# A change to a kernel

A Trainium2 kernel in Tile. Each change is traced through the code before it is run; then its result is given, and at the end why.

## The reference

~~~python
import numpy as np
import jax
import jax.numpy as jnp
def _softmax(x, axis=-1):
    return jax.nn.softmax(x, axis=axis)
def _gelu(x):
    return jax.nn.gelu(x, approximate=True)
def _silu(x):
    return jax.nn.silu(x)
def _sigmoid(x):
    return jax.nn.sigmoid(x)
def _layernorm(x, axis=-1, eps=1e-05):
    m = jnp.mean(x, axis=axis, keepdims=True)
    v = jnp.var(x, axis=axis, keepdims=True)
    return (x - m) / jnp.sqrt(v + eps)
def _scatter_add(tgt, idx, src, axis=0):
    return tgt.at[idx].add(src)
def _segment_sum(src, seg, n):
    return jax.ops.segment_sum(src, seg, n)
kernel_name = 'mk_cond_resid_d1_seqx_r2_c37050'
def setup_inputs(seed: int=0):
    np.random.seed(seed)
    _w = jnp.asarray
    def _rec_inputs():
        import jax
        import jax.numpy as jnp
        _rk = jax.random.key(seed)
        x = 7.22e-05 + 1 * jax.random.normal(jax.random.fold_in(_rk, 1), (8, 512, 1024), jnp.float32)
        _lenS = 512 - jax.random.randint(jax.random.fold_in(_rk, 7), (8,), 0, max(1, 512 // 4) + 1, jnp.int32)
        _lenS2 = 512 - jax.random.randint(jax.random.fold_in(_rk, 8), (8,), 0, max(1, 512 // 4) + 1, jnp.int32)
        cond_2048 = jax.random.bernoulli(jax.random.fold_in(_rk, 11), 0.5063, (8, 1024)).astype(jnp.float32)
        return (x, cond_2048)
    x, cond_2048 = _rec_inputs()
    def _L0_cond_setup():
        import jax, jax.numpy as jnp
        import numpy as np
        NH = 8
        NEG = -1e+30
        key = jax.random.key(seed)
        k1, k2, k3, k4 = jax.random.split(key, 4)
        B, D, T = (4, 512, 1024)
        x = jax.random.normal(k1, (B, D, T), dtype=jnp.float32)
        mask = jax.random.randint(k2, (B, T), 0, 2).astype(jnp.float32)
        lim = float(np.sqrt(6.0 / (D + D)))
        Wq = jax.random.uniform(k3, (D, D), dtype=jnp.float32, minval=-lim, maxval=lim)
        Wo = jax.random.uniform(k4, (D, D), dtype=jnp.float32, minval=-lim, maxval=lim)
        return {'x': x, 'mask': mask, 'Wq': Wq, 'Wo': Wo}
    _L0_cond_all = _L0_cond_setup()
    _L0_cond_in = {k: v for k, v in _L0_cond_all.items() if k in ('Wq', 'Wo')}
    del _L0_cond_all
    return {'x': x, 'cond_2048': cond_2048, 'L0_cond_Wq': _L0_cond_in['Wq'], 'L0_cond_Wo': _L0_cond_in['Wo']}
def reference(x, cond_2048, L0_cond_Wq, L0_cond_Wo):
    import jax
    import jax.numpy as jnp
    def _L0_cond_ref(x, mask, Wq, Wo):
        import jax, jax.numpy as jnp
        import numpy as np
        NH = 8
        NEG = -1e+30
        B, D, T = x.shape
        dk = D // NH
        scale = 1.0 / jnp.sqrt(jnp.asarray(dk, x.dtype))
        xt = jnp.transpose(x, (0, 2, 1))
        q = xt @ Wq.T
        qh = q.reshape(B, T, NH, dk).transpose(0, 2, 1, 3)
        scores = scale * jnp.einsum('bhqd,bhkd->bhqk', qh, qh)
        cmask = mask[:, None, None, :]
        rmask = mask[:, None, :, None]
        logits = (scores * cmask + (1.0 - cmask) * NEG) * rmask
        attn = jax.nn.softmax(logits, axis=-1)
        ctx = jnp.einsum('bhqk,bhkd->bhqd', attn, qh)
        ctx = ctx.transpose(0, 2, 1, 3).reshape(B, T, D)
        out = ctx @ Wo.T
        return jnp.transpose(out, (0, 2, 1))
    x = x + _L0_cond_ref(x, cond_2048, L0_cond_Wq, L0_cond_Wo)
    return x
_drawn_inputs = setup_inputs
def setup_inputs(seed=0):
    import zlib
    import numpy as np
    out = dict(_drawn_inputs(seed))
    spreads = {}
    factors = {}
    for name, (base, spread) in spreads.items():
        noise = np.random.default_rng([zlib.crc32(name.encode()), seed]).standard_normal(out[name].shape)
        drawn = base * np.exp(spread * noise) if base else spread * noise
        out[name] = jnp.asarray(drawn.astype(out[name].dtype))
    for name, factor in factors.items():
        out[name] = (out[name] * factor).astype(out[name].dtype)
    return out
~~~

## The kernel

This version passes the check below. Parts that the changes do not touch are left out, as marked.

~~~python
import math
from collections import defaultdict, deque
from contextlib import ExitStack
import concourse.bass as bass
import concourse.tile as tile
from concourse import mybir
from concourse.masks import make_identity
from concourse._compat import with_exitstack
F32 = mybir.dt.float32
I32 = mybir.dt.int32
AF = mybir.ActivationFunctionType
ALU = mybir.AluOpType
AX = mybir.AxisListType
PSUM = bass.MemoryType.PSUM
DRAM = bass.MemoryType.DRAM
NH = 8
NEG = -1e30
BIG = 3.0e38
Q = 32
SHORT = 544
LONG = 576
TINY = 1e-26
@with_exitstack
def attention_of_all_tokens(ctx, tc, x, mask, out, ident, wqT, woT):
    nc = tc.nc
    B, D, T = x.shape
    P = 128
    DK = D // NH
    SCALE = 1.0 / math.sqrt(DK)
    ND = D // P
    NT = T // P
    NB = 512
    NN = T // NB
    G = NB // P
    A = P // Q
    sb = ctx.enter_context(tc.tile_pool(name="gsb", bufs=2))
    ps = ctx.enter_context(tc.tile_pool(name="gps", bufs=2, space=PSUM))
    dr = ctx.enter_context(tc.tile_pool(name="gdr", bufs=2, space=DRAM))
    def bank(name):
        return ps.tile([P, NB], F32, tag="t", name=name, bufs=4)
    xs, cqs, ncs, npens = {}, {}, {}, {}
    def load_batch(b):
        xs[b] = []
        for c in range(ND):
            xt = sb.tile([P, T], F32, tag="x", name=f"x_{b}_{c}", bufs=ND)
            nc.sync.dma_start(xt, x[b, c * P : (c + 1) * P, :])
            xs[b].append(xt)
    def load_mask(b):
        cq = sb.tile([P, NT], F32, tag="cq", name=f"cq_{b}")
        with nc.allow_non_contiguous_dma(reason="a column of the mask"):
            nc.sync.dma_start(cq, mask[b].rearrange("(t p) -> p t", p=P))
        n = sb.tile([P, NB], F32, tag="nc", name=f"nc_{b}")
# ... lines 53 to 58 left out
        npen = sb.tile([P, T], F32, tag="npen", name=f"npen_{b}")
# ... lines 60 to 63 left out
    def prep_tasks(b, pr):
        nm = f"{b}_{pr}"
        qT = sb.tile([P, T], F32, tag="qT", name=f"qT_{nm}", bufs=1)
        def project(n):
# ... lines 68 to 80 left out
            for h in range(2):
                rows = slice(h * DK, (h + 1) * DK)
                q2 = sb.tile([P, T], F32, tag="q2", name=f"q2_{nm}_{h}", bufs=3)
# ... lines 84 to 86 left out
                k2 = sb.tile([P, NB], F32, tag="k2", name=f"k2_{nm}_{h}", bufs=3)
                nc.gpsimd.tensor_tensor(k2, q2[:, 0:NB], ncs[b], ALU.mult)
                q2s[b, pr, h], k2s[b, pr, h] = q2, k2
        def values():
            v = sb.tile([P, T], F32, tag="v", name=f"v_{nm}", bufs=1)
            nc.vector.transpose(
                v.rearrange("p (j b) -> p b j", j=Q), qT.rearrange("p (b j) -> p b j", j=Q)
            )
            vds[b, pr] = dr.tile([P, T], F32, tag="vd", name=f"vd_{nm}", bufs=3)
            nc.sync.dma_start(vds[b, pr], v)
        return [lambda n=n: project(n) for n in range(NN)] + [values]
    vds = {}
    def spread(b, pr, h):
        if (b, pr) not in vds:
            return
        v4 = sb.tile([P, DK, T // Q], F32, tag="v4", name=f"v4_{b}_{pr}_{h}", bufs=2)
        for a in range(A):
            nc.sync.dma_start(
                v4[a * Q : (a + 1) * Q, :, :].rearrange("i (d j) b -> i d (j b)", d=2),
                vds[b, pr][h * DK : (h + 1) * DK, :].rearrange("(d i) n -> i d n", i=Q),
            )
        v4s[b, pr, h] = v4
    es, rs, sums, ris, tes, rbs, cTs, avs = {}, {}, {}, {}, {}, {}, {}, {}
    def scores(u):
# ... lines 111 to 113 left out
        s = ps.tile([P, T], F32, tag="s", name=f"s_{nm}")
# ... lines 115 to 123 left out
        if c == 0:
            sums[b, pr, h] = sb.tile([P, NT], F32, tag="sum", name=f"sum_{nm}")
            rs[b, pr, h] = sb.tile([P, T // Q, NT, Q], F32, tag="r", name=f"r_{nm}")
        e = sb.tile([P, T], F32, tag="e", name=f"e_{nm}", bufs=3)
        least = sb.tile([P, 1], F32, tag="least", name=f"least_{nm}", bufs=4)
# ... lines 129 to 135 left out
    def turn(u):
        b, pr, h, c = u
        nc.vector.transpose(
            rs[b, pr, h][:, :, c, :], es.pop(u).rearrange("p (b j) -> p b j", j=Q)
        )
    def invert(head):
        ris[head] = sb.tile([P, NT], F32, tag="ri", name="ri_%d_%d_%d" % head)
        nc.vector.reciprocal(ris[head], sums.pop(head))
    def shares(head):
# ... lines 145 to 149 left out
        rt = sb.tile([NT, P], F32, tag="rt", name=f"rt_{nm}")
        nc.scalar.copy(rt, pt[:NT, :P])
        row = dr.tile([NT, P], F32, tag="row", name=f"row_{nm}")
        nc.sync.dma_start(row, rt)
        if h == 0:
            rbs[b, pr] = sb.tile([P, T], F32, tag="rb", name=f"rb_{nm}", bufs=1)
# ... lines 156 to 159 left out
    def attend(head, part):
# ... lines 161 to 180 left out
        if h == 0:
            tes[b, pr] = [
                sb.tile([P, NT, A, Q], F32, tag=f"te{m}", name=f"te{m}_{nm}", bufs=1)
                for m in range(2)
            ]
            cTs[b, pr] = [
                sb.tile([P, NB], F32, tag="cT", name=f"cT_{nm}_{n}", bufs=10) for n in range(NN)
# ... lines 188 to 205 left out
        if h == 1 and pr == ND - 1:
            outs.extend(lambda ec=ec, n=n: output(b, ec, n) for n in range(NN) for ec in range(ND))
    def output(b, ec, n):
        nm = f"{b}_{ec}_{n}"
        cols = slice(n * NB, (n + 1) * NB)
        xr = sb.tile([P, NB], F32, tag="xr", name=f"xr_{nm}")
# ... lines 212 to 221 left out
        o = sb.tile([P, NB], F32, tag="o", name=f"o_{nm}")
# ... lines 223 to 228 left out
    with tc.manual_schedule():
# ... lines 230 to 236 left out
        for i in range(len(heads) + 1):
            head = heads[i] if i < len(heads) else None
            before = heads[i - 1] if i else None
            if head:
                b, pr, h = head
                if h == 0:
                    nxt = order.index((b, pr)) + 1
                    if nxt < len(order):
                        preps.extend(prep_tasks(*order[nxt]))
                elif pr == ND - 2 and b + 1 < B:
                    load_batch(b + 1)
# ... lines 248 to 270 left out
def attention_of_kept_tokens(ctx, tc, x, mask, wq, wo, out, ident, wqT, woT, verdict, flag):
    nc = tc.nc
    B, D, T = x.shape
    P = 128
    DK = D // NH
    SCALE = 1.0 / math.sqrt(DK)
    ND = D // P
    NT = T // P
    NB = 512
    NN = T // NB
    G = NB // P
    A = P // Q
    NQ = 4
    NC = -(-LONG // P)
    LAST = NC - 1
    LP = LAST * P
    W = NC * P
    assert LP < SHORT < LONG == LP + DK and DK == P // 2
    NK = KH = END = 0
    sizes, places = [], []
    heads = [slice(h * DK, (h + 1) * DK) for h in range(2)]
    def fit_to(n):
        nonlocal NK, KH, END
        NK, KH, END = n, n // 2, n - LP
        assert DK % END == 0
        sizes[:] = [P] * LAST + [END]
        places[:] = [slice(END + c * P, END + (c + 1) * P) for c in range(LAST)] + [slice(0, END)]
    sb = ctx.enter_context(tc.tile_pool(name="fsb", bufs=2))
    ps = ctx.enter_context(tc.tile_pool(name="fps", bufs=2, space=PSUM))
    dr = ctx.enter_context(tc.tile_pool(name="fdr", bufs=2, space=DRAM))
    keep = ctx.enter_context(tc.tile_pool(name="keep", bufs=1))
    quadrant = keep.tile([P, A], F32, name="quadrant")
    within = keep.tile([P, Q], F32, name="within")
    key = keep.tile([P, NC], F32, name="key")
    kept = keep.tile([P, B], F32, name="kept")
    origin = keep.tile([P, B, NT], I32, name="origin")
    placed = keep.tile([P, B, NT], F32, name="placed")
    block_origin = keep.tile([P, B, NT], I32, name="block_origin")
    pads = keep.tile([P, B, NC], F32, name="pads")
    pens = keep.tile([P, B, NC], F32, name="pens")
    blanks = keep.tile([P, B, NC], F32, name="blanks")
    low = keep.tile([P, 2, LAST], F32, name="low")
    lowest = keep.tile([P, DK], F32, name="lowest")
    sums = [keep.tile([P, 2, NC], F32, name=f"sums_{i}") for i in range(2)]
    ris = [keep.tile([P, Q], F32, name=f"ris_{i}") for i in range(2)]
    homes = [keep.tile([B * NT, P], F32, name=f"home_{i}") for i in range(2)]
    seen = {}
    ranks = dr.tile([B * NT, P], F32, name="ranks", bufs=1)
    rows_of_x = [dr.tile([T + 1, D], F32, name=f"xd_{b}", bufs=1) for b in range(B)]
    def bank(name, tag="t"):
        return ps.tile([P, NB], F32, tag=tag, name=name, bufs=2)
# ... lines 322 to 324 left out
    def load_again(b, r):
        if r == 0:
            xs[b] = []
        xs[b].append(sb.tile([P, ND, NB], F32, tag="x", name=f"xe_{b}_{r}", bufs=NN))
        nc.sync.dma_start(
            xs[b][r], x[b, :, r * NB : (r + 1) * NB].rearrange("(d p) t -> p d t", d=ND)
        )
    def load_piece(b, r, queue=None):
        features = x[b].rearrange("(a d f) t -> d a f t", a=A, d=ND)
        if r == 0:
            xs[b] = []
        xs[b].append(sb.tile([P, ND, NB], F32, tag="x", name=f"x_{b}_{r}", bufs=NN))
        for d in range(ND):
            (queue or nc.sync).dma_start(
                xs[b][r][:, d, :], features[d][..., r * NB : (r + 1) * NB]
            )
    def turn_first(i):
        r, at = divmod(i * P, NB)
        pt = bank(f"xt_0_{i}", ("t", "av")[i % 2])
        for d in range(ND):
            nc.tensor.transpose(pt[:, d * P : (d + 1) * P], xs[0][r][:, d, at : at + P], ident)
        tag = "oc" if i < NC else "xin"
        xt = sb.tile([P, D], F32, tag=tag, name=f"xt_0_{i}", bufs=NC)
        nc.scalar.copy(
            xt.rearrange("p (a d f) -> p a d f", a=A, d=ND),
            pt.rearrange("p (d a f) -> p a d f", d=ND, a=A),
        )
        nc.gpsimd.dma_start(rows_of_x[0][i * P : (i + 1) * P, :], xt)
    def mean_first():
        xbars[0] = keep.tile([P, ND, NN], F32, name="xbar_0")
        for r in range(NN):
            nc.vector.tensor_reduce(xbars[0][:, :, r], xs[0][r], axis=AX.X, op=ALU.add)
    def turn(b, i):
        n = T // NQ
        r, at = divmod(i * n, NB)
        xt = sb.tile([P, n // Q, P], F32, tag="xt", name=f"xt_{b}_{i}", bufs=2)
# ... lines 361 to 364 left out
        def store():
            for a in range(A):
                to = rows_of_x[b][i * n : (i + 1) * n, a * P : (a + 1) * P]
                nc.sync.dma_start(
                    to.rearrange("(k t) c -> t k c", t=Q), xt[a * Q : (a + 1) * Q, :, :]
                )
        stores[1].append(store)
    def end_rows(b):
        nc.gpsimd.dma_start(rows_of_x[b][T : T + 1, :], seen["zero"])
    def add_features(b, i):
        r, d = divmod(i, ND)
        if i == 0:
            xbars[b] = sb.tile([P, ND, NN], F32, tag="xbar", name=f"xbar_{b}")
        junk = sb.tile([P, NB], F32, tag="junka", name=f"junka_{b}_{i}", bufs=1)
        nc.scalar.activation(junk, xs[b][r][:, d, :], AF.Copy, accum_out=xbars[b][:, d, r : r + 1])
    def mean_of(b):
        total = sb.tile([P, ND], F32, tag="total", name=f"total_{b}")
        nc.vector.tensor_tensor(total, xbars[b][:, :, 0], xbars[b][:, :, 1], ALU.add)
        xmeans[b] = sb.tile([P, ND, A], F32, tag="mean", name=f"mean_{b}")
        nc.vector.tensor_tensor(
            xmeans[b],
            total.unsqueeze(2).to_broadcast([P, ND, A]),
            quadrant.unsqueeze(1).to_broadcast([P, ND, A]),
            ALU.mult,
        )
    def place_ranks(b):
        rank = sb.tile([P, T], F32, tag="rank", name=f"rank_{b}", bufs=1)
        found = sb.tile([P, NC], F32, tag="found", name=f"found_{b}")
        if b:
            source = sb.tile([P, NC], I32, tag="source", name=f"source_{b}")
        else:
            source = keep.tile([P, NC], I32, name="source_0")
        searches[b] = rank, found, source
    def load_ranks(b, queue=None):
        place_ranks(b)
        (queue or nc.sync).dma_start(
            searches[b][0],
            ranks[b * NT : (b + 1) * NT, :].rearrange("c p -> (c p)").partition_broadcast(P),
        )
    def search(b, i):
        rank, found, source = searches[b]
        junk = sb.tile([P, T], F32, tag="junk", name=f"junk_{b}_{i}", bufs=1)
        col = slice(i, i + 1)
        n = T - i * P
        nc.vector.tensor_scalar(
            junk[:, :n], rank[:, i * P :], key[:, col], 0.0, ALU.is_le, ALU.add, accum_out=found[:, col]
        )
        nc.vector.tensor_scalar(source[:, col], found[:, col], float(i * P), None, ALU.add)
    def gather(b, i):
        n = sizes[i]
        if i == 0:
            xins[b] = []
        xin = sb.tile([P, D], F32, tag="xin", name=f"xin_{b}_{i}", bufs=NC)
        nc.gpsimd.indirect_dma_start(
            out=xin[:n, :],
            out_offset=None,
            in_=rows_of_x[b],
            in_offset=bass.IndirectOffsetOnAxis(ap=searches[b][2][:n, i : i + 1], axis=0),
        )
        xins[b].append(xin)
    def collect(b, i, tag="t", copy=None):
        n = sizes[i]
        xin = xins[b][i]
        pt = bank(f"xc_{b}_{i}", tag)
        for d in range(ND):
            nc.tensor.transpose(
                pt[:, d * n : (d + 1) * n], xin[:n, d * P : (d + 1) * P], ident[:n, :n]
            )
        (copy or nc.vector.tensor_copy)(
            xcs[b][:, :, i * P : i * P + n],
            pt[:, : ND * n].rearrange("p (d n) -> p d n", d=ND),
        )
    def put_mean(b):
        xcs[b] = sb.tile([P, ND, NK + 1], F32, tag="xc", name=f"xc_{b}", bufs=2)
        pm = bank(f"mean_{b}")
        for d in range(ND):
            nc.tensor.matmul(
                pm[d * Q : (d + 1) * Q, :A], within, xmeans[b][:, d, :], start=True, stop=True
            )
        nc.vector.tensor_scalar(xcs[b][:, :, NK], pm[:, :A], 1.0 / T, None, ALU.mult)
    qTs, qms, vs, tops, biases, shares = {}, {}, {}, {}, {}, {}
    def project(pair, hf):
        b, pr = pair
        nm = f"{b}_{pr}"
        if hf == 0:
            qTs[pair] = sb.tile([P, W], F32, tag="qT", name=f"qT_{nm}", bufs=2)
# ... lines 451 to 462 left out
        if hf == 1:
# ... lines 464 to 467 left out
            qms[pair] = sb.tile([P, 1], F32, tag="qm", name=f"qm_{nm}", bufs=4)
            nc.vector.tensor_copy(qms[pair], pq[:, KH : KH + 1])
    def turn_values(pair, last):
        nm = "%d_%d" % pair
        qT = qTs[pair]
        if not last:
            vs[pair] = sb.tile([P, NC, P], F32, tag="v", name=f"v_{nm}", bufs=2)
# ... lines 475 to 485 left out
    def square(pair):
        sq = sb.tile([P, NC, P], F32, tag="sq", name="sq_%d_%d" % pair, bufs=1)
        nc.scalar.activation(sq, vs[pair], AF.Square)
        return sq
    def top_of(pair, sq):
        nm = "%d_%d" % pair
        lengths = sb.tile([P, 2 * NC], F32, tag="len", name=f"len_{nm}")
        nc.vector.tensor_reduce(
            lengths,
            sq.rearrange("p c (h d) -> p (c h) d", h=2),
            axis=AX.X,
            op=ALU.add,
        )
        tops[pair] = sb.tile([P, 1], F32, tag="top", name=f"top_{nm}")
        nc.vector.tensor_reduce(tops[pair], lengths, axis=AX.X, op=ALU.max)
    def bias_of(pair):
        b, pr = pair
        nm = f"{b}_{pr}"
        pt = bank(f"top_{nm}")
        nc.tensor.transpose(pt[:, :P], tops.pop(pair).to_broadcast([P, P]), ident)
        m = sb.tile([P, 1], F32, tag="m", name=f"m_{nm}")
        note(nc.vector.tensor_reduce(m, pt[:, :P], axis=AX.X, op=ALU.max))
        nc.vector.tensor_scalar(m, m, -SCALE, None, ALU.mult)
        biases[pair] = sb.tile([P, NC], F32, tag="bias", name=f"bias_{nm}")
        nc.vector.tensor_scalar(biases[pair], pens[:, b, :], m, None, ALU.add)
    def blank_share(pair):
        b, pr = pair
        nm = f"{b}_{pr}"
        share = sb.tile([P, NC], F32, tag="share", name=f"share_{nm}")
        nc.scalar.activation(share, biases[pair], AF.Exp)
        nc.vector.tensor_tensor(share, share, blanks[:, b, :], ALU.mult)
        nc.vector.tensor_tensor(share, pads[:, b, :], share, ALU.subtract)
        shares[pair] = share
# ... lines 519 to 521 left out
    def note(read):
        reader[0] = reader[0] or read.ins.name
    def scores(pair, c):
        qT, nm = qTs[pair], "%d_%d_%d" % (*pair, c)
        acc = sums[pair[1] % 2]
        if c < LAST:
            e = sb.tile([P, 2, 2, KH], F32, tag="e", name=f"e_{nm}", bufs=4)
            s = [ps.tile([P, 2, NB], F32, tag="s", name=f"s_{nm}_{h}") for h in range(2)]
# ... lines 530 to 542 left out
        else:
            e = sb.tile([P, 2, KH], F32, tag="el", name=f"el_{nm}")
            s = ps.tile([P, 2, NB], F32, tag="s", name=f"s_{nm}")
# ... lines 546 to 566 left out
    def weigh(pair, c, cross):
# ... lines 568 to 572 left out
        for r in range(2):
            rows = slice(r * DK, (r + 1) * DK)
            hf = r ^ cross
            for h in range(2):
# ... lines 577 to 583 left out
                if reader[1]:
                    tc.add_manual_dep(mm.ins, reader[1], behind, reason="other row tiles' banks")
                    reader[1] = None
    def weigh_behind(pair, before, c):
        cross = c in (2, 4)
        reader[1], reader[0] = reader[0], None
        if c == 0:
            if before:
                weigh(before, LAST - 1, cross)
                weigh(before, LAST, cross)
            return
        if c > 1:
            weigh(pair, c - 2, cross)
        weigh(pair, c - 1, cross)
    def place_contexts(pair):
        cTs[pair] = sb.tile([P, NK], F32, tag="cT", name="cT_%d_%d" % pair, bufs=2 * ND)
        return cTs[pair]
    def end_values(pair):
        cT = place_contexts(pair)
        for hf, av in enumerate(avs.pop(pair)):
            nc.scalar.copy(cT[:, hf * KH : (hf + 1) * KH], av[:, :KH])
    def end_values_last(pair):
        cT = place_contexts(pair)
        for hf, av in enumerate(avs.pop(pair)):
            cols = slice(hf * KH, (hf + 1) * KH)
            nc.vector.tensor_tensor(cT[:, cols], av[:, :KH], rbs[pair][:, cols], ALU.mult)
        nc.vector.tensor_copy(cT[:, NK - 1 : NK], qms.pop(pair))
    def spread(pair, inv):
        rb = rbs[pair] = sb.tile([P, W], F32, tag="rb", name="rb_%d_%d" % pair)
# ... lines 613 to 624 left out
    def inverses(pair):
        b, pr = pair
        acc, ri = sums[pr % 2], ris[pr % 2]
        nc.vector.tensor_tensor(
            acc, acc, shares.pop(pair).unsqueeze(1).to_broadcast([P, 2, NC]), ALU.add
        )
        nc.vector.tensor_tensor(low, low, acc[:, :, :LAST], ALU.min)
        nc.vector.tensor_scalar(acc[:, :, :LAST], acc[:, :, :LAST], TINY, None, ALU.max)
        inv = ri[:, : 2 * NC].rearrange("p (h c) -> p h c", h=2)
        nc.vector.reciprocal(inv[:, :, :LAST], acc[:, :, :LAST])
        nc.vector.tensor_copy(inv[:, :, LAST], acc[:, :, LAST])
        return inv
    def invert(pair):
# ... lines 638 to 640 left out
        rt = sb.tile([P, Q], F32, tag="rt", name=f"rt_{b}_{pr}")
        nc.vector.transpose(rt, ri)
        row = dr.tile([2, NC, A, Q], F32, tag="row", name=f"row_{b}_{pr}")
# ... lines 644 to 647 left out
        rb = sb.tile([P, W], F32, tag="rb", name=f"rb_{b}_{pr}")
# ... lines 649 to 654 left out
    def sum_last(pair):
        rb = rbs[pair]
        end = rb[:, LP : LP + DK]
        nc.vector.tensor_tensor(end, end, rb[:, LP + DK : W], ALU.add)
        nc.vector.tensor_tensor(lowest, lowest, end, ALU.min)
        nc.vector.tensor_scalar(end, end, TINY, None, ALU.max)
        nc.vector.reciprocal(end, end)
    def contexts(pair):
        sum_last(pair)
        cT, rb = cTs[pair], rbs.pop(pair)
        nc.vector.tensor_tensor(cT, cT, rb[:, :NK], ALU.mult)
        nc.vector.tensor_copy(cT[:, NK - 1 : NK], qms.pop(pair))
    ods, gs, wholes, pos = {}, {}, {}, {}
    def place_outputs(b):
        if b not in ods:
            ods[b] = dr.tile([NK, D], F32, tag="od", name=f"od_{b}")
        return ods[b]
    def output(b, i, k, of=2):
# ... lines 673 to 690 left out
        oc = sb.tile([P, D], F32, tag="oc", name=f"oc_{b}_{i}", bufs=NC)
# ... lines 692 to 695 left out
    def begin_output(b, i):
# ... lines 697 to 706 left out
        pa = sb.tile([P, D], F32, tag="xin", name=f"pa_{b}_{i}", bufs=NC)
        note(nc.scalar.copy(pa[:n, :], po[:n, :]))
        partials[i] = pa
    def end_output(b, i, tag):
        n = sizes[i]
        od = place_outputs(b)
        po = bank(f"po_{b}_{i}", tag)
        nc.tensor.matmul(
            po[:n, :],
            cTs[b, ND - 1][:, i * P : i * P + n],
            woT[:, ND - 1, :],
            start=True,
            stop=True,
        )
        oc = sb.tile([P, D], F32, tag="oc", name=f"oc_{b}_{i}", bufs=NC)
        nc.vector.tensor_tensor(oc[:n, :], po[:n, :], partials[i][:n, :], ALU.add)
        nc.sync.dma_start(od[places[i], :], oc[:n, :])
    def place_blocks():
        for a in range(A):
            for j in range(A):
                nc.vector.tensor_copy(
                    block_origin[a * Q : (a + 1) * Q, :, j::A],
                    placed[j * Q : (j + 1) * Q, :, a * (NT // A) : (a + 1) * (NT // A)],
                )
    def in_blocks(t):
        return t.rearrange("(k f) (a n) -> a f k n", f=Q, a=A)
    def load_rows(b, i):
        g = sb.tile([P, D], F32, tag="g", name=f"g_{b}_{i}", bufs=NT)
        rows = rows_of_x[b][:T, :].rearrange("(a n) c -> a n c", a=A)
        nc.sync.dma_start(g, rows[:, i * Q : (i + 1) * Q, :])
        gs[b, i] = g
    def finish_blocks(b, i):
        if i == 0:
            wholes[b] = sb.tile([P, D // Q, T // A], F32, tag="whole", name=f"whole_{b}", bufs=1)
        whole = wholes[b]
        nc.vector.transpose(
            whole[:, :, i * Q : (i + 1) * Q], gs.pop((b, i)).rearrange("p (k f) -> p k f", f=Q)
        )
        n = NT if b + 3 < B else G
        if (i + 1) % n == 0:
            cols = slice((i + 1 - n) * Q, (i + 1) * Q)
            def store():
                for a in range(A):
                    nc.sync.dma_start(
                        in_blocks(out[b])[a][:, :, cols], whole[a * Q : (a + 1) * Q, :, cols]
                    )
            stores[0].append(store)
    def fetch_last(b):
        for i in range(NT):
            tag, bufs = ("xin", NC) if i < NC else ("g", NT)
            g = sb.tile([P, D], F32, tag=tag, name=f"g_{b}_{i}", bufs=bufs)
            rows = min(NK, END + (i + 1) * P)
            nc.gpsimd.indirect_dma_start(
                out=g,
                out_offset=None,
                in_=ods[b][0:rows, :],
                in_offset=bass.IndirectOffsetOnAxis(ap=origin[:, b, i : i + 1], axis=0),
            )
            gs[b, i] = g
    def fetch(b, i):
        nc.gpsimd.indirect_dma_start(
            out=gs[b, i],
            out_offset=None,
            in_=ods[b],
            in_offset=bass.IndirectOffsetOnAxis(ap=block_origin[:, b, i : i + 1], axis=0),
            compute_op=ALU.add,
        )
    def finish_tokens(b, i):
        r, at = divmod(i * P, NB)
        xr = xs[b][r][:, :, at : at + P]
        pt = bank(f"o_{b}_{i}", ("t", "av")[i % 2])
        for d in range(ND):
            cols = slice(d * P, (d + 1) * P)
            nc.tensor.transpose(pt[:, cols], gs[b, i][:, cols], ident)
        nc.vector.tensor_tensor(xr, pt.rearrange("p (d t) -> p d t", d=ND), xr, ALU.add)
        nc.scalar.dma_start(
            out[b, :, i * P : (i + 1) * P].rearrange("(d p) t -> p d t", d=ND), xr
        )
    def issue_stores():
        for store in stores[1]:
            store()
        stores[1] = stores[0]
        stores[0] = []
    pairs = [(b, pr) for b in range(B) for pr in range(ND)]
    def load_weights(w, nm, queue=None):
        ws = []
        for e in range(ND):
            t = sb.tile([P, D], F32, tag="g", name=f"{nm}_{e}", bufs=NT)
            (queue or nc.sync).dma_start(t, w[e * P : (e + 1) * P, :])
            ws.append(t)
        return ws
    def turn_weights(wT, nm, d, tag="t"):
        pt = bank(f"{nm}_t{d}", tag)
        for e in range(ND):
            nc.tensor.transpose(
                pt[:, e * P : (e + 1) * P], weights[nm][e][:, d * P : (d + 1) * P], ident
            )
        nc.scalar.copy(wT[:, d, :], pt)
    def early():
        BC = B * NT
        mrow = keep.tile([BC, P], F32, name="mrow")
        nc.sync.dma_start(mrow, mask.rearrange("b (c p) -> (b c) p", p=P))
        for r in range(NN):
            load_piece(0, r)
        make_identity(nc, ident)
        ones = keep.tile([P, P], F32, name="ones")
        nc.gpsimd.memset(ones, 1.0)
        upto = keep.tile([P, P], F32, name="upto")
        before = keep.tile([BC, B, NT], F32, name="before")
        same = keep.tile([BC, B], F32, name="same")
        def where(t, src, pattern, op, base, mult):
            nc.gpsimd.affine_select(
                t, src, pattern=pattern, compare_op=op, fill=0.0, base=base, channel_multiplier=mult
            )
        where(upto, ones, [[1, P]], ALU.is_ge, 0, -1)
        where(same, ones[:BC, :B], [[-NT, B]], ALU.is_ge, 0, 1)
        where(same, same, [[NT, B]], ALU.is_ge, NT - 1, -1)
        nc.gpsimd.tensor_copy(before, same.unsqueeze(2).to_broadcast([BC, B, NT]))
        where(before, before, [[NT, B], [1, NT]], ALU.is_gt, 0, -1)
        nc.gpsimd.iota(
            key, pattern=[[P, NC]], base=0, channel_multiplier=1, allow_small_or_imprecise_dtypes=True
        )
        for ri in ris:
            nc.gpsimd.memset(ri, 1.0)
        nc.vector.tensor_reduce(
            quadrant, ident.rearrange("p (a f) -> p a f", a=A), axis=AX.X, op=ALU.add
        )
        nc.vector.tensor_reduce(
            within, ident.rearrange("p (a f) -> p f a", a=A), axis=AX.X, op=ALU.add
        )
        totals = keep.tile([BC, 2], F32, name="totals")
        spread = keep.tile([BC, 2, P], F32, name="spread")
        odd = keep.tile([BC, P], F32, name="odd")
        nc.vector.tensor_reduce(totals[:, 0:1], mrow, axis=AX.X, op=ALU.add)
        nc.vector.tensor_tensor(odd, mrow, mrow, ALU.mult)
        nc.vector.tensor_tensor(odd, odd, mrow, ALU.not_equal)
        nc.vector.tensor_reduce(totals[:, 1:2], odd, axis=AX.X, op=ALU.add)
        nc.vector.tensor_copy(spread, totals.unsqueeze(2).to_broadcast([BC, 2, P]))
        pt = bank("mcol_t")
        nc.tensor.transpose(pt[:, :BC], mrow, ident[:BC, :BC])
        mcol = keep.tile([P, BC], F32, name="mcol")
        nc.scalar.copy(mcol, pt[:, :BC])
        pr = bank("rank_t")
        nc.tensor.matmul(pr[:BC, :P], mcol, upto, start=True, stop=False)
        nc.tensor.matmul(
            pr[:BC, :P], before.rearrange("p b c -> p (b c)"), spread[:, 0, :], start=False, stop=True
        )
        pk = bank("kept_t", "av")
        nc.tensor.matmul(pk[:, 0:B], spread[:, 0, :], same, start=True, stop=True)
        nc.tensor.matmul(pk[:, B : B + 1], spread[:, 1, :], ones[:BC, 0:1], start=True, stop=True)
        rank = keep.tile([BC, P], F32, name="rank_row")
        nc.scalar.copy(rank, pr[:BC, :P])
        nc.gpsimd.dma_start(ranks, rank)
        seen["mrow"], seen["rank"] = mrow, rank
        nc.vector.tensor_copy(kept, pk[:, 0:B])
        most = keep.tile([P, 2], F32, name="most")
        nc.vector.tensor_scalar(most[:, 1:2], pk[:, B : B + 1], float(T), None, ALU.mult)
        place_ranks(0)
        for r in range(NN):
            pt = bank(f"rank_{r}")
            for i in range(G):
                chunk = r * G + i
                nc.tensor.matmul(
                    pt[:, i * P : (i + 1) * P],
                    ident[:BC, chunk : chunk + 1].to_broadcast([BC, P]),
                    rank,
                    start=True,
                    stop=True,
                )
            nc.scalar.copy(searches[0][0][:, r * NB : (r + 1) * NB], pt)
        for i in range(NT):
            turn_first(i)
        nc.vector.tensor_scalar(key[DK:P, LAST:NC], key[DK:P, LAST:NC], float(-DK), None, ALU.add)
        nc.vector.tensor_reduce(most[:, 0:1], kept, axis=AX.X, op=ALU.max)
        nc.vector.tensor_tensor(most[:, 0:1], most[:, 0:1], most[:, 1:2], ALU.add)
        nc.vector.tensor_scalar(verdict, most[:, 0:1], float(2 * T), None, ALU.min)
        nc.vector.memset(low, 1.0)
        nc.vector.memset(lowest, 1.0)
        nc.vector.memset(flag, 1)
        seen["zero"] = keep.tile([1, D], F32, name="zero")
        nc.vector.memset(seen["zero"], 0.0)
        for b in range(2):
            end_rows(b)
        for b in range(B):
            nc.vector.tensor_scalar(pads[:, b, :], key, kept[:, b : b + 1], None, ALU.is_ge)
        nc.vector.tensor_scalar(pens, pads, NEG, None, ALU.mult)
        for i in range(NC):
            search(0, i)
        mean_first()
    def count_blanks():
        for c in range(LAST):
            nc.vector.tensor_scalar(blanks[:, :, c], kept, -1.0, float(NK), ALU.mult, ALU.add)
        nc.vector.tensor_scalar(
            blanks[:DK, :, LAST], kept[:DK, :], -1.0, float(KH), ALU.mult, ALU.add
        )
        nc.vector.tensor_scalar(blanks[:DK, :, LAST], blanks[:DK, :, LAST], 0.0, None, ALU.max)
        nc.vector.tensor_scalar(
            blanks[DK:P, :, LAST], kept[DK:P, :], -1.0, float(NK), ALU.mult, ALU.add
        )
        nc.vector.tensor_scalar(
            blanks[DK:P, :, LAST], blanks[DK:P, :, LAST], float(KH), None, ALU.min
        )
    def place_all():
        BC = B * NT
        mrow, rank = seen["mrow"], seen["rank"]
        home, wrap = homes
        nc.vector.tensor_scalar(home, rank, float(-NK), None, ALU.add)
        nc.vector.tensor_tensor(home, home, mrow, ALU.mult)
        nc.vector.tensor_scalar(home, home, float(NK - 1 + END), None, ALU.add)
        nc.vector.tensor_scalar(wrap, home, float(NK), float(-NK), ALU.is_ge, ALU.mult)
        nc.vector.tensor_tensor(home, home, wrap, ALU.add)
    def turn_places():
        BC = B * NT
        pt = bank("home_t")
        nc.tensor.transpose(pt[:, :BC], homes[0], ident[:BC, :BC])
        nc.vector.tensor_copy(placed, pt[:, :BC].rearrange("p (b c) -> p b c", c=NT))
        nc.vector.tensor_copy(origin, placed)
    def plan():
        todo = defaultdict(list)
        held = {}
        def put(b, pr, c, task, *args, rank=0):
            todo[b, pr, c].append((rank, task, args))
        def squares(pair):
            turn_values(pair, True)
            held[pair] = square(pair)
        def bias_and_share(pair):
            bias_of(pair)
            blank_share(pair)
        for p, (b, pr) in enumerate(pairs[:-1]):
            ahead = pairs[p + 1]
            put(b, pr, 0, project, ahead, 0, rank=5)
            put(b, pr, 1, project, ahead, 1, rank=5)
            put(b, pr, 2, turn_values, ahead, False, rank=5)
            put(b, pr, 3, squares, ahead, rank=5)
            put(b, pr, 4, lambda pair: top_of(pair, held.pop(pair)), ahead, rank=0)
            put(b, pr, 4, bias_and_share, ahead, rank=4)
        for n in range(1, B):
            if n == 1:
                turns = [(0, 0, 2), (0, 0, 4), (0, 1, 0), (0, 1, 1)]
                finds = [(0, 1, 2), (0, 1, 3), (0, 1, 4), (0, 2, 0), (0, 2, 1)]
                feats = [(0, 0, 2)] * 2 + [(0, 0, 3)] * 2 + [(0, 0, 4)] * 2 + [(0, 1, 0), (0, 1, 1)]
                takes = finds
                means, mean = (0, 1, 3), (0, 2, 2)
                turned = [(0, 2, 2), (0, 2, 3), (0, 2, 3), (0, 2, 4), (0, 2, 4)]
            else:
                b = n - 2
                if n == 2:
                    loads = [(0, 1, 3), (0, 1, 4)]
                    turns = [(0, 2, 2), (0, 2, 4), (0, 3, 1), (0, 3, 2)]
                    feats = [(0, 2, 3)] * 2 + [(0, 2, 4)] * 2
                    feats += [(0, 3, 0), (0, 3, 1), (0, 3, 2), (0, 3, 4)]
                else:
                    loads = [(b, 0, 1), (b, 0, 2)]
                    turns = [(b, 1, 1), (b, 2, 1), (b, 3, 1), (b, 3, 2)]
                    feats = [(b, 1, 1), (b, 1, 2), (b, 1, 4), (b, 2, 1), (b, 2, 2), (b, 2, 4)]
                    feats += [(b, 3, 2), (b, 3, 4)]
                for r in range(NN):
                    put(*loads[r], load_piece, n, r)
                put(b, 2, 0, load_ranks, n)
                finds = takes = [(b + 1, 0, i) for i in range(NC)]
                means, mean = (b + 1, 0, 1), (b + 1, 0, 2)
                turned = [(b + 1, 1, 2), (b + 1, 1, 2), (b + 1, 2, 2), (b + 1, 2, 2), (b + 1, 2, 0)]
            for i in range(NQ):
                put(*turns[i], turn, n, i, rank=1)
            for i in range(NN * ND):
                put(*feats[i], add_features, n, i, rank=1)
            for i in range(NC):
                put(*finds[i], search, n, i)
                put(*takes[i], gather, n, i, rank=2)
                put(*turned[i], collect, n, i, rank=6)
            put(*means, mean_of, n)
            put(*mean, put_mean, n, rank=5.5)
        for b in range(B - 1):
            nxt = b + 1
            if b < B - 3:
                for i in range(LAST - 1):
                    put(nxt, i + 1, 3, output, b, i, 0, rank=6)
                    put(nxt, i + 1, 4, output, b, i, 1, rank=6)
                put(nxt, 3, 2, output, b, LAST, 0, 1, rank=6)
                put(nxt + 1, 0, 3, output, b, LAST - 1, 0, rank=6)
                put(nxt + 1, 0, 4, output, b, LAST - 1, 1, rank=6)
                after = [(nxt + 1, i // NC, i % NC) for i in range(4 * NC)]
                firsts, slots = after[3:], after[6:]
                ends = [(1, 4), (2, 0), (2, 1), (2, 4), (3, 0), (3, 0), (3, 1), (3, 4)]
                ends = [(nxt + 1, *at) for at in ends]
            elif b == B - 3:
                for i in range(LAST - 1):
                    put(nxt, i + 1, 3, output, b, i, 0, rank=6)
                    put(nxt, i + 1, 4, output, b, i, 1, rank=6)
                put(nxt, 3, 2, output, b, LAST - 1, 0, 1, rank=6)
                put(nxt, 3, 2, output, b, LAST, 0, 1, rank=6)
                firsts = [(nxt, 3, i) for i in range(NC)] + [(nxt + 1, 0, i) for i in range(NT - NC)]
                slots = [(nxt + 1, 0, (i + 1) // 2) for i in range(NT)]
                ends = [(0, 3), (0, 4), (1, 0), (1, 1), (1, 1), (1, 2), (1, 4), (2, 0)]
                ends = [(nxt + 1, *at) for at in ends]
            else:
                put(nxt, 0, 4, output, b, 0, 0, 1, rank=6)
                put(nxt, 1, 2, output, b, LAST, 0, 1, rank=6)
                put(nxt, 1, 3, output, b, 1, 0, 1, rank=6)
                put(nxt, 1, 4, output, b, 2, 0, 1, rank=6)
                put(nxt, 2, 3, output, b, 3, 0, 1, rank=6)
                slots = [(nxt, 2, 4)] + [(nxt, 3, (i + 1) // 2) for i in range(NT - 1)]
                ends = [(nxt, 3, c) for c in (1, 2, 3, 4, 4)]
                firsts = [(nxt, 1, 2), (nxt, 1, 3), (nxt, 1, 4), (nxt, 2, 0)]
                firsts += [(nxt, 2, i) for i in range(4)]
            for i in range(NT):
                put(*firsts[i], load_rows, b, i, rank=1)
                put(*slots[i], fetch, b, i, rank=3)
            for i, at in enumerate(ends):
                put(*at, finish_blocks, b, i, rank=2)
        last = B - 1
        for r in range(NN):
            put(last, 0, 1 + r, load_again, last, r)
        for i in range(LAST):
            put(last, 3, 1 + i, begin_output, last, i, rank=7)
        for d in range(ND):
            put(0, 3, 3 + d // 2, turn_weights, woT, "wo", d, rank=7)
        put(0, 1, 1, place_all, rank=1)
        put(0, 1, 2, turn_places, rank=7)
        for b in range(2, B):
            put(0, 2, b % NC, end_rows, b, rank=2)
        put(0, 2, 2, place_blocks, rank=0)
        return todo
    def late(n):
        fit_to(n)
        ods.clear()
        begun.clear()
        reader[:] = None, None
        weights["wq"] = load_weights(wq, "wq")
        mean_of(0)
        for i in range(NC):
            gather(0, i)
        count_blanks()
        for r in range(NN):
            load_piece(1, r, nc.gpsimd)
        load_ranks(1, nc.gpsimd)
        put_mean(0)
        for i in range(NC):
            collect(0, i, ("t", "av")[i % 2], nc.scalar.copy)
            if i < ND:
                turn_weights(wqT, "wq", i, ("av", "t")[i % 2])
        weights["wo"] = load_weights(wo, "wo", nc.gpsimd)
        for hf in range(2):
            project(pairs[0], hf)
        turn_values(pairs[0], False)
        turn_values(pairs[0], True)
        top_of(pairs[0], square(pairs[0]))
        bias_of(pairs[0])
        blank_share(pairs[0])
        todo = plan()
        inv = None
        for p, pair in enumerate(pairs):
            b, pr = pair
            before = pairs[p - 1] if p else None
            final = p + 1 == len(pairs)
            for c in range(NC):
                scores(pair, c)
                weigh_behind(pair, before, c)
                if c == 0 and before:
                    end_values(before)
                    if final:
                        inv = inverses(before)
                    else:
                        invert(before)
                tasks = sorted(todo[b, pr, c], key=lambda t: t[0])
                for rank, task, args in tasks:
                    if rank < 5:
                        task(*args)
                if final and c == 1:
                    spread(before, inv)
                    contexts(before)
                elif before and not final and c == 3:
                    contexts(before)
                for rank, task, args in tasks:
                    if rank >= 5:
                        task(*args)
                issue_stores()
        last = pairs[-1]
        weigh_behind(None, last, 0)
        spread(last, inverses(last))
        begin_output(B - 1, LAST)
        sum_last(last)
        end_values_last(last)
        for j, i in enumerate((0, LAST, *range(1, LAST))):
            end_output(B - 1, i, ("t", "av")[j % 2])
        for i in range(5, NT):
            finish_blocks(B - 2, i)
        issue_stores()
        worst = sb.tile([P, 2], F32, tag="worst", name="worst")
        nc.vector.tensor_reduce(
            worst[:, 0:1], low.rearrange("p h c -> p (h c)"), axis=AX.X, op=ALU.min
        )
        nc.vector.tensor_reduce(worst[:, 1:2], lowest, axis=AX.X, op=ALU.min)
        nc.vector.tensor_tensor(worst[:, 0:1], worst[:, 0:1], worst[:, 1:2], ALU.min)
        pt = bank("worst_t")
        nc.tensor.transpose(pt[:1, :P], worst[:, 0:1], ident)
        one = sb.tile([1, 1], F32, tag="one", name="one")
        nc.vector.tensor_reduce(one, pt[:1, :P], axis=AX.X, op=ALU.min)
        nc.vector.tensor_scalar(one, one, TINY, None, ALU.is_lt)
        nc.vector.tensor_copy(flag, one)
        issue_stores()
        fetch_last(B - 1)
        for i in range(NT):
            finish_tokens(B - 1, i)
    return early, late
@with_exitstack
def turn_all_weights(ctx, tc, weights, ident):
    nc = tc.nc
    P, ND, D = weights[0][1].shape
    sb = ctx.enter_context(tc.tile_pool(name="wsb", bufs=2 * ND))
    ps = ctx.enter_context(tc.tile_pool(name="wps", bufs=2, space=PSUM))
    for k, (w, wT) in enumerate(weights):
        rows = []
        for e in range(ND):
            t = sb.tile([P, D], F32, tag="w", name=f"w_{k}_{e}")
            nc.sync.dma_start(t, w[e * P : (e + 1) * P, :])
            rows.append(t)
        for d in range(ND):
            pt = ps.tile([P, D], F32, tag="wt", name=f"wt_{k}_{d}")
            for e in range(ND):
                nc.tensor.transpose(
                    pt[:, e * P : (e + 1) * P], rows[e][:, d * P : (d + 1) * P], ident
                )
            nc.scalar.copy(wT[:, d, :], pt)
@with_exitstack
def kernel_body(
    ctx: ExitStack,
    tc: tile.TileContext,
    x: bass.AP,
    mask: bass.AP,
    wq: bass.AP,
    wo: bass.AP,
    out: bass.AP,
):
    nc = tc.nc
    B, D, T = x.shape
    P = 128
    ND = D // P
    const = ctx.enter_context(tc.tile_pool(name="const", bufs=1))
    ident = const.tile([P, P], F32, name="ident")
    wqT = const.tile([P, ND, D], F32, name="wqT")
    woT = const.tile([P, ND, D], F32, name="woT")
    verdict = const.tile([P, 1], I32, name="verdict")
    flag = const.tile([1, 1], I32, name="flag")
    with ExitStack() as pools:
        early, late = attention_of_kept_tokens(
            pools, tc, x, mask, wq, wo, out, ident, wqT, woT, verdict, flag
        )
        with tc.manual_schedule():
            early()
        fit = nc.values_load(verdict[0:1, 0:1], min_val=0, max_val=2 * T)
        with tc.If(fit < SHORT) as short:
            with tc.manual_schedule():
                late(SHORT)
        with short.Else():
            with tc.If(fit < LONG):
                with tc.manual_schedule():
                    late(LONG)
    again = nc.values_load(flag[0:1, 0:1], min_val=0, max_val=1)
    with tc.If(again > 0):
        turn_all_weights(tc, [(wq, wqT), (wo, woT)], ident)
        attention_of_all_tokens(tc, x, mask, out, ident, wqT, woT)
_INS = ['x', 'cond_2048', 'L0_cond_Wq', 'L0_cond_Wo']
_OUTS = [((8, 512, 1024), 'float32')]
def kernel(**inputs):
    import numpy as _np
    import concourse.bacc as _bacc
    import concourse.tile as _tile
    from concourse import mybir as _mybir
    from concourse.bass_utils import run_bass_kernel_spmd as _run
    nc = _bacc.Bacc("TRN2", target_bir_lowering=False, num_devices=1)
    arrays, args = {}, []
    for name in _INS:
        a = _np.ascontiguousarray(inputs[name])
        arrays[f"in_{name}_dram"] = a
        args.append(nc.dram_tensor(f"in_{name}_dram", a.shape, _mybir.dt.from_np(a.dtype), kind="ExternalInput").ap())
    for i, (shape, dtype) in enumerate(_OUTS):
        dt = _mybir.dt.from_np(_np.dtype(dtype))
        args.append(nc.dram_tensor(f"out_{i}_dram", shape, dt, kind="ExternalOutput").ap())
    with _tile.TileContext(nc) as tc:
        kernel_body(tc, *args)
    r = _run(nc, [arrays], core_ids=[0])
    got = tuple(r.results[0][f"out_{i}_dram"] for i in range(len(_OUTS)))
    return got[0]
~~~

## The check

Each version is built for the chip and then run in the instruction-level simulator with its race detector on. The run must end, and the outputs must be finite and agree with the reference within bounds. A version can fail by a data race, a semaphore race, a deadlock, NaN or inf, wrong values, a read of memory that it has not written, or a refusal by the build. The simulator fills memory that was never written with NaN and refuses most reads of bytes that still belong to an earlier tile. Tile gives a tile its slot at its first write; tiles of one tag take their slots in the order in which the code first writes them, while other ready work may be reordered; a deadlock over slots is found when the kernel is built. The race detector takes semaphore waits and drains, with what follows from them, as order. Queue order serves between TensorE's matmuls and transposes, except in the row-tile case below; on another engine it does not order a compute instruction's write after an earlier compute instruction's read, whatever the distance. It also counts as data races, when nothing orders them, two engines on one PSUM bank and 32-partition quadrant, reads included; two matmuls from different row tiles of one tiling mode into one bank and quadrant; and two Pool instructions in which different Q7 cores both read or both write the same 16 partitions, the cores being counted from each operand's start partition. A wait on an engine's compute instruction covers its earlier compute instructions. Most reads of SBUF or PSUM bytes last written under another tensor's name are refused, padding included.

## Change 1, to the kernel above

~~~diff
--- before.py
+++ after.py
@@ -987,28 +987,28 @@
                 put(nxt + 1, 0, 4, output, b, LAST - 1, 1, rank=6)
                 after = [(nxt + 1, i // NC, i % NC) for i in range(4 * NC)]
                 firsts, slots = after[3:], after[6:]
-                ends = [(1, 4), (2, 0), (2, 1), (2, 4), (3, 0), (3, 0), (3, 1), (3, 4)]
+                ends = [(1, 4), (2, 0), (2, 1), (2, 4), (3, 0), (3, 0), (3, 1), (3, 1)]
                 ends = [(nxt + 1, *at) for at in ends]
             elif b == B - 3:
-                for i in range(LAST - 1):
+                for i in range(2):
                     put(nxt, i + 1, 3, output, b, i, 0, rank=6)
                     put(nxt, i + 1, 4, output, b, i, 1, rank=6)
-                put(nxt, 3, 2, output, b, LAST - 1, 0, 1, rank=6)
-                put(nxt, 3, 2, output, b, LAST, 0, 1, rank=6)
-                firsts = [(nxt, 3, i) for i in range(NC)] + [(nxt + 1, 0, i) for i in range(NT - NC)]
-                slots = [(nxt + 1, 0, (i + 1) // 2) for i in range(NT)]
-                ends = [(0, 3), (0, 4), (1, 0), (1, 1), (1, 1), (1, 2), (1, 4), (2, 0)]
+                put(nxt, 3, 1, output, b, 2, 0, 1, rank=6)
+                put(nxt, 3, 2, output, b, 3, 0, 1, rank=6)
+                put(nxt, 3, 3, output, b, LAST, 0, 1, rank=6)
+                firsts = [(nxt, 2 + i // NC, i % NC) for i in range(2, 2 + NT)]
+                slots = [(nxt, 3, 4)] + [(nxt + 1, 0, i // 2) for i in range(NT - 1)]
+                ends = [(0, 2), (0, 2), (0, 4), (1, 0), (1, 1), (1, 1), (1, 2), (1, 4)]
                 ends = [(nxt + 1, *at) for at in ends]
             else:
                 put(nxt, 0, 4, output, b, 0, 0, 1, rank=6)
-                put(nxt, 1, 2, output, b, LAST, 0, 1, rank=6)
-                put(nxt, 1, 3, output, b, 1, 0, 1, rank=6)
+                put(nxt, 1, 2, output, b, 1, 0, 1, rank=6)
+                put(nxt, 1, 3, output, b, LAST, 0, 1, rank=6)
                 put(nxt, 1, 4, output, b, 2, 0, 1, rank=6)
-                put(nxt, 2, 3, output, b, 3, 0, 1, rank=6)
-                slots = [(nxt, 2, 4)] + [(nxt, 3, (i + 1) // 2) for i in range(NT - 1)]
-                ends = [(nxt, 3, c) for c in (1, 2, 3, 4, 4)]
-                firsts = [(nxt, 1, 2), (nxt, 1, 3), (nxt, 1, 4), (nxt, 2, 0)]
-                firsts += [(nxt, 2, i) for i in range(4)]
+                put(nxt, 2, 2, output, b, 3, 0, 1, rank=6)
+                firsts = [(nxt, 1 + i // NC, i % NC) for i in range(NT)]
+                slots = [(nxt, 2, 3), (nxt, 2, 4)] + [(nxt, 3, i // 2) for i in range(NT - 2)]
+                ends = [(nxt, 3, c) for c in (0, 1, 1, 2, 2, 4)]
             for i in range(NT):
                 put(*firsts[i], load_rows, b, i, rank=1)
                 put(*slots[i], fetch, b, i, rank=3)
@@ -1089,7 +1089,7 @@
         end_values_last(last)
         for j, i in enumerate((0, LAST, *range(1, LAST))):
             end_output(B - 1, i, ("t", "av")[j % 2])
-        for i in range(5, NT):
+        for i in range(NT - 2, NT):
             finish_blocks(B - 2, i)
         issue_stores()
         worst = sb.tile([P, 2], F32, tag="worst", name="worst")
~~~

### Trace

1. The hunks, in order (B=8, ND=4, NT=8, NC=5, LAST=4, G=4; a place is (batch, pr, c)).
   - First `ends` (b=0..4): block 7 moves from (nxt+1,3,4) to (nxt+1,3,1). Touches tags "g" (8 slots) and "whole" (1 slot), and the store lists.
   - b=5 branch: outputs 2, 3 and LAST move to (6,3,1), (6,3,2), (6,3,3). `firsts`, `slots` and `ends` are all redrawn. Touches tags "g", "oc", "od", "whole" and the bank used by `output`.
   - b=6 branch: the order of outputs 1 and LAST is swapped, output 3 moves to (7,2,2), `firsts` and `slots` are redrawn, and `ends` grows from 5 to 6.
   - Tail of `late`: `range(5, NT)` becomes `range(NT - 2, NT)`.

2. First hunk, b=4 (places in batch 6). `after[3:]` gives loads from (6,0,3) to (6,2,0). `after[6:]` gives fetches from (6,1,1) to (6,2,3). Block 7 is fetched at (6,2,3) and finished at (6,3,1), so `gs.pop((b, i))` comes after the fetch. Block 6 is fetched at (6,2,2) and finished at (6,3,1). For b=0 the same relative places hold in batch 2. The move is consistent.

3. b=5 loads, evaluated: `[(nxt, 2 + i // NC, i % NC) for i in range(2, 2 + NT)]` has i=2..9, giving (6,2,2), (6,2,3), (6,2,4), (6,3,0), (6,3,1), (6,3,2), (6,3,3), (6,3,4), which is eight entries. Question: does any load write its "g" slot before the code has written the read that frees it?
   - b=4 blocks are freed at (6,1,4), (6,2,0), (6,2,1), (6,2,4), (6,3,0), (6,3,0), (6,3,1), (6,3,1).
   - Pairs: (2,2) after (1,4); (2,3) after (2,0); (2,4) after (2,1); (3,0) after (2,4); (3,1) after (3,0); (3,2) after (3,0); (3,3) after (3,1); (3,4) after (3,1).
   - The last pair explains the first hunk: with rank 1 for loads and rank 2 for finishes, the old (3,4) would have put the load ahead of its release.
   Every release precedes its load in code order, so there is no slot cycle here.

4. b=5 fetches: `[(nxt, 3, 4)] + [(nxt + 1, 0, i // 2) for i in range(NT - 1)]`. Block 0 is at (6,3,4), 1 and 2 at (7,0,0), 3 and 4 at (7,0,1), 5 and 6 at (7,0,2), 7 at (7,0,3). Block 7 is loaded at (6,3,4) and fetched at (7,0,3). Finishes are 0 and 1 at (7,0,2), 2 at (7,0,4), 3 at (7,1,0), 4 and 5 at (7,1,1), 6 at (7,1,2), 7 at (7,1,4). Each follows its fetch. At (7,0,2) the rank 2 finishes take blocks 0 and 1, while the rank 3 fetches take 5 and 6, so no tile is shared.

5. Question: does the first fetch read rows of `ods[5]` that no output has written? `in_=ods[b]` covers all NK rows. Outputs 0 and 1 run in halves at (6,1,3)/(6,1,4) and (6,2,3)/(6,2,4), 2 at (6,3,1), 3 at (6,3,2), LAST at (6,3,3). All five chunks are traced before (6,3,4), and `places` covers END plus four times 128 rows. The DRAM tile carries the dependency, so the Pool's DMA waits for the writes; the Trainium skill's page on DMA requires such a wait on the completion, since shared queues give no order. The inside of `output` is partly left out and no failure is inferred from it.

6. b=6 loads: `(nxt, 1 + i // NC, i % NC)` gives (7,1,0) to (7,1,4), then (7,2,0), (7,2,1), (7,2,2). b=5 releases are (0,2), (0,2), (0,4), (1,0), (1,1), (1,1), (1,2), (1,4) in batch 7. Load 3 at (1,3) follows (1,0); load 4 at (1,4) follows (1,1); load 7 at (2,2) follows (1,4). The others have more room. No load overtakes its release.

7. b=6 outputs: 0 at (7,0,4), 1 at (7,1,2), LAST at (7,1,3), 2 at (7,1,4), 3 at (7,2,2). All five are present, once each. Fetches: 0 at (7,2,3), 1 at (7,2,4), 2 and 3 at (7,3,0), 4 and 5 at (7,3,1), 6 and 7 at (7,3,2). The first fetch follows output 3 by one step, and load 7 at (7,2,2) precedes fetch 7. The contexts of (6,3) are finished by `contexts(before)` at (7,0,3), before rank 6 of (7,0,4).

8. b=6 finishes: 0 at (7,3,0), fetched at (7,2,3); 1 and 2 at (7,3,1), fetched at (2,4) and (3,0); 3 and 4 at (7,3,2), fetched at (3,0) and (3,1); 5 at (7,3,4), fetched at (3,1). Six in the plan plus `range(NT - 2, NT)` = 6, 7 makes eight. No key is popped twice or missed.

9. Single slot "whole". `n = NT if b + 3 < B else G`: 8 for b=4, 4 for b=5 and b=6. whole_4's store is appended at (6,3,1) and issued by the `issue_stores()` of (6,3,2); whole_5 is first written at (7,0,2). whole_5's stores are appended at (7,1,0) and (7,1,4), the second issued at (7,2,0); whole_6 starts at (7,3,0). For whole_6, block 3 at (7,3,2) stores columns 0:128 one step later. Block 7 after the loop stores 128:256: the first `issue_stores()` shifts the list, and the one after `flag` issues it. No output column is dropped, and each reuse follows its stores in code.

10. Slots of "cT". Eight cT slots: the contexts of (7,0), placed at (7,1,0), take the slot of (5,0), whose last output is now at (6,3,3). No later context takes the slots of batch 6's contexts. These close.

11. PSUM row tiles. `cross = c in (2, 4)` swaps which row tile writes which bank, and `reader[1]` supplies the wait. The skill's PSUM page says different row tiles may not share a bank at once. Moving output 3 from (7,2,3) to (7,2,2) may remove a noted read from step 3. Does the wait vanish? Pair (0,0) of the same passing plan has at c=2 and c=3 only `turn`, `add_features`, `turn_values` and `squares`; the printed parts of these show no PSUM read, so the wait there is supplied in lines left out, plausibly in `scores` or in `turn_values`. That `scores` runs before each `weigh_behind` is printed; it is partly left out, as are `output` and `weigh`. Step 3 of (7,2) is then of a kind that occurs already. Extra outputs at (6,3,1) and (6,3,3) follow the `weigh` calls of their step, so their matmuls are later on TensorE.

12. Banks of the moved outputs. At (6,3,1), rank 6 puts the output after `project` of rank 5. At (7,2,2) it follows `turn_values`. None falls between two halves of another output: the last split pair ends at (6,2,4). Tile orders same-bank accesses of two engines.

13. End of `late`: `fetch_last` takes "g" for blocks 5 to 7, after finishes 6 and 7 of batch 6, so slots are free. No operand, shape or space total changes.

14. Weighing: every moved load, fetch, finish and store was counted and no certain fault appeared. The riskiest new access is the fetch of block 0 of batch 5 at (6,3,4), closed by `put(nxt, 3, 3, output, b, LAST, 0, 1, rank=6)`. The remaining doubt is step 11's partly hidden row-tile wait, a possible data race. A pass is forecast.

Verdict before the run: it passes the check (chance of passing: 88 in 100).

### Result

The version passed the check. It also gave the right result on a Trainium2 chip.

## Why change 1 passed

A near version produced NaN or inf:

~~~text
NonfiniteError: od_5_6182 has 9216 nan elements, 14.0625% of the runs that the gather moves
~~~

From that version to this one:

~~~diff
--- before.py
+++ after.py
@@ -991,9 +991,10 @@
                 ends = [(nxt + 1, *at) for at in ends]
             elif b == B - 3:
-                for i in range(LAST - 1):
+                for i in range(2):
                     put(nxt, i + 1, 3, output, b, i, 0, rank=6)
                     put(nxt, i + 1, 4, output, b, i, 1, rank=6)
-                put(nxt, 3, 2, output, b, LAST - 1, 0, 1, rank=6)
-                put(nxt, 3, 2, output, b, LAST, 0, 1, rank=6)
+                put(nxt, 3, 1, output, b, 2, 0, 1, rank=6)
+                put(nxt, 3, 2, output, b, 3, 0, 1, rank=6)
+                put(nxt, 3, 3, output, b, LAST, 0, 1, rank=6)
                 firsts = [(nxt, 2 + i // NC, i % NC) for i in range(2, 2 + NT)]
                 slots = [(nxt, 3, 4)] + [(nxt + 1, 0, i // 2) for i in range(NT - 1)]
~~~

The riskiest place is the first gather from `ods[5]`. `slots = [(nxt, 3, 4)]` puts it at (6,3,4), and `fetch` reads the whole tile through `in_=ods[b]`. It is rank 3, ahead of any rank 6 output of that step. So all five chunks must be written by (6,3,3). `put(nxt, 3, 1, output, b, 2, 0, 1, rank=6)` and the two puts after it do this.

The near version kept `for i in range(LAST - 1)`. That splits output 2 over (6,3,3) and (6,3,4) with rank 6, so its second half came after the gather. The message fits: block 0 moves 128 rows of 512, which is 65536 elements. 9216 of them are 18 rows, or 14.0625%. Those 18 are likely the tokens whose places lie in chunk 2. The message names `od_5` but not the chunk, and the store inside `output` is partly left out.

The rule comes from the code: a gather traced before a write cannot wait for it. The kernel before the change had the same split, but its `slots` began at (7,0,0), after (6,3,4).

The trace in hindsight. Step 5 decided it: it placed all five outputs of batch 5 before (6,3,4), exactly the order that the near version broke. Step 14 credits the LAST line; the near version differs also in output 2, whose second half stood at (6,3,4).

Step 1 is false in "outputs 2, 3 and LAST move to (6,3,1), (6,3,2), (6,3,3)": output 3 was already at (6,3,2), as `LAST - 1` is 3, and stays there. Only 2 and LAST move.

Step 11 rested on a guess ("plausibly in `scores`") and on left-out lines. The pass settles its doubt for the simulator; the correct chip result shows that run only. The recounted places in steps 2 to 10 hold. One remark in step 6 does not: "The others have more room" is false for loads 0 and 2, which follow their releases by three steps, as loads 3, 4 and 7 do; only loads 1, 5 and 6 have four.

To carry over. When a schedule change moves a gather earlier, list the step and rank of the last write to every chunk of the tile that the gather's `in_` covers, split halves included, and require each to be traced before the first gather that covers it.
